# A change to a kernel

A Trainium2 kernel in raw Bass. Each change is traced through the code before it is run; then its result is given, and at the end why.

## The inputs

The reference program's inputs, by name, type and shape:

~~~text
x: float32 [128, 64, 128]
ctx_1024: float32 [128, 64, 128]
mask_1x1xSxS2_if1: int32 [1, 1, 64, 64]
mask_BxS2_if1: int32 [128, 64]
g_xattn: float32 [4]
g_ffn: float32 [4]
L0_xattn_Wq: float32 [128, 128]
L0_xattn_Wk: float32 [128, 128]
L0_xattn_Wv: float32 [128, 128]
L0_xattn_Wp: float32 [128, 128]
L0_xattn_bp: float32 [128]
L0_ffn_ln_gamma: float32 [128]
L0_ffn_ln_beta: float32 [128]
L0_ffn_router_w: float32 [8, 128]
L0_ffn_gate_up_w: float32 [8, 768, 128]
L0_ffn_down_w: float32 [8, 128, 384]
L0_ffn_shared_gate_up_w: float32 [256, 128]
L0_ffn_shared_down_w: float32 [128, 128]
L1_xattn_Wq: float32 [128, 128]
L1_xattn_bq: float32 [128]
L1_xattn_Wk: float32 [128, 128]
L1_xattn_bk: float32 [128]
L1_xattn_Wv: float32 [128, 128]
L1_xattn_bv: float32 [128]
L1_xattn_Wo: float32 [128, 128]
L1_xattn_bo: float32 [128]
L1_ffn_gate_w: float32 [8, 128]
L1_ffn_gate_b: float32 [8]
L1_ffn_rms_w: float32 [8]
L1_ffn_w1: float32 [8, 128, 256]
L1_ffn_b1: float32 [8, 256]
L1_ffn_w2: float32 [8, 256, 128]
L1_ffn_b2: float32 [8, 128]
L2_xattn_w_q: float32 [128, 128]
L2_xattn_w_k: float32 [128, 128]
L2_xattn_w_v: float32 [128, 128]
L2_xattn_w_o: float32 [128, 128]
L2_ffn_weight: float32 [128, 128]
L2_ffn_bias: float32 [128]
L3_xattn_Wq: float32 [16, 128, 8]
L3_xattn_bq: float32 [16, 8]
L3_xattn_Wk: float32 [16, 128, 8]
L3_xattn_bk: float32 [16, 8]
L3_xattn_Wv: float32 [16, 128, 8]
L3_xattn_bv: float32 [16, 8]
L3_xattn_Wo: float32 [128, 128]
L3_xattn_bo: float32 [128]
L3_ffn_router_w: float32 [8, 128]
L3_ffn_w1: float32 [8, 512, 128]
L3_ffn_b1: float32 [8, 512]
L3_ffn_w2: float32 [8, 128, 512]
L3_ffn_b2: float32 [8, 128]
~~~

## The kernel

This version passes the check below. Parts that the changes do not touch are left out, as marked.

~~~python
from contextlib import ExitStack
import numpy as np
import concourse.bass as bass
from concourse import mybir
F32 = mybir.dt.float32
F16 = mybir.dt.float16
BF16 = mybir.dt.bfloat16
F8 = mybir.dt.float8e4
I32 = mybir.dt.int32
ALU = mybir.AluOpType
ACT = mybir.ActivationFunctionType
AX = mybir.AxisListType.X
# ... lines 13 to 15 left out
TOK = BATCH * SEQ
TILES = TOK // P
LT = 4
CW = LT * P
CHUNKS = TILES // LT
NP = CHUNKS + 1
NK = CHUNKS + 2
NS = TILES + 2
NT = TILES + 1
# ... lines 25 to 30 left out
K0 = 4
# ... lines 32 to 38 left out
GT = 8
NG = TILES // GT
# ... lines 41 to 50 left out
def program(nc, a, out):
    xg = nc.dram_tensor("xg", (XROWS, XW), F32, kind="Internal").ap()
    yg = nc.dram_tensor("yg", (YROWS, D), F32, kind="Internal").ap()
    with ExitStack() as ctx:
# ... lines 55 to 62 left out
        x_sb = sb("x_sb", [P, (TILES + LT) * D])
# ... lines 64 to 132 left out
        tokc = sb("tokc", [P, TILES])
# ... lines 134 to 139 left out
        msel = sb("msel", [P, NG, 2, GT, E], BF16)
# ... lines 141 to 144 left out
        mpos = sb("mpos", [P, NG, 2, GT])
        posi = sb("posi", [P, NG, 2, GT], I32)
# ... lines 147 to 174 left out
        s_ps, s_max, s_sub, p_ok, t_ps, pt_ok, pv_ps, rd_ok, at_sb = map(
            sem, ("s_ps", "s_max", "s_sub", "p_ok", "t_ps", "pt_ok", "pv_ps", "rd_ok", "at_sb"))
# ... lines 177 to 199 left out
        CREDITED = [pt_ok, s_sub, t_ps, pv_ps, at_sb, y_ps, x_up, s_ps,
# ... lines 201 to 228 left out
        def _(sp):
# ... lines 230 to 233 left out
            x_tiles = x_sb[:, 0:TILES * D].rearrange("p (t d) -> p t d", d=D)
# ... lines 235 to 325 left out
            def experts(lay):
# ... lines 327 to 332 left out
                if lay == 0:
                    sp.wait_ge(m["sc_done"], 16 * 2 * TILES)
                else:
                    for k in range(4):
                        sp.wait_ge(m[f"sd{k}"], 16 * 2 * GT * (NG // 4))
# ... lines 338 to 370 left out
        def _(pool):
            e = pool
            for s in CREDITED:
                e.sem_inc(s, K0)
# ... lines 375 to 378 left out
            fill(x_sb[:, TILES * D:], 0.0)
# ... lines 380 to 396 left out
            assert n_init[0] == N_INIT
            def ln(ph, i, u):
                n = val(i, u, 1, ph * NP + 1)
                e.wait_ge(ln_mv, n)
                e.tensor_tensor(ve[:, :], mv[:, :, 1], eps[:, :], ALU.add).then_inc(ln_eps, 1)
                e.wait_ge(ln_eps, n)
                e.tensor_tensor(rstd[:, :], ve[:, :], mhalf[:, :], ALU.pow).then_inc(ln_rstd, 1)
            def rope(i, u, k, dst, cos, sin, done, j):
                e.wait_ge(q_ev, val(i, u, 5, j + 2))
                e.tensor_tensor(dst, dst, cos, ALU.mult).then_inc(rope1, 1)
                rot = kv_rot[:, :].rearrange("p (a b) -> p a b", b=cos.shape[-1])
                e.tensor_tensor(rot, rot, sin, ALU.mult).then_inc(rope1, 1)
                e.wait_ge(rope1, val(i, u, 4, 2 * k + 2))
                e.tensor_tensor(dst, dst, rot, ALU.add).then_inc(done, 1)
            def rope_k(i, u):
                rope(i, u, 0, v3(kT[:, :], 8), cosk[:, :].rearrange("p (a b) -> p a b", a=1).broadcast_to([P, 8, SEQ]),
                     sink[:, :].rearrange("p (a b) -> p a b", a=1).broadcast_to([P, 8, SEQ]), kt_ok, 0)
            def rope_v(i, u):
                rot = v3(kv_rot[:, :], 8)
                e.wait_ge(q_ev, val(i, u, 5, 4))
                e.tensor_tensor(v3(v32[:, :], 8), v3(v32[:, :], 8),
                                cosv[:, :].rearrange("p (a b) -> p a b", a=1).broadcast_to([P, 8, SEQ]), ALU.mult).then_inc(rope1, 1)
                e.tensor_tensor(rot, rot, sinv[:, :].rearrange("p (a b) -> p a b", a=1).broadcast_to([P, 8, SEQ]), ALU.mult)\
                    .then_inc(rope1, 1)
                e.wait_ge(rope1, val(i, u, 4, 4))
                if i is not None or u >= 2:
                    e.wait_ge(pv_ps, val(i, u - 1, LT, K0))
                for par in range(2):
                    rows_ = slice(64 * par, 64 * par + 64)
                    m = e.tensor_tensor(v2[rows_, u % 2, :, :].rearrange("p t (x y) -> p (t x) y", y=32)[:, :, DH * par:DH * par + DH],
                                    v3(v32[rows_, :], 64), v3(kv_rot[rows_, :], 64), ALU.add)
                m.then_inc(v_ok, 1)
                e.wait_ge(v_ok, val(i, u, 1, 1))
            def x_bias(lay, i, u):
                if lay == 2:
                    return
                e.wait_ge(ln_xn, val(i, u, 1, ATT[lay] * NP + 1))
                e.tensor_tensor(v3(xs(i, u, 0, LT), LT), v3(xs(i, u, 0, LT), LT),
                                gbo[:, :].rearrange("p (a d) -> p a d", a=1).broadcast_to([P, LT, D]), ALU.add).then_inc(x_b, 1)
            def y_sum(i, u):
                m = MO[0]
                e.wait_ge(m[f"yi{u % 2}"], 16 * (u // 2 + 1) if i is None else i * 16 + 16 * (u // 2 + 1))
                e.tensor_tensor(yin[u % 2][:, :, 0, :], yin[u % 2][:, :, 0, :], yin[u % 2][:, :, 1, :], ALU.add)\
                    .then_inc(m["y2"], 1)
            def attention(lay):
                if lay == 0:
                    rope_k(None, 0)
                if lay == 1:
                    y_sum(None, 0)
                    y_sum(None, 1)
                ln(ATT[lay], None, 0)
                if lay == 0:
                    rope_v(None, 0)
                    rope_k(None, 1)
                ln(ATT[lay], None, 1)
                if lay != 2:
                    e.wait_ge(gb_ok, lay - lay // 3 + 1)
                def turn(i, u):
                    if lay == 0:
                        rope_v(i, u + 1)
                    if lay == 1 and u + 2 < CHUNKS:
                        y_sum(i, u + 2)
                    if i is not None or u + 2 <= CHUNKS:
                        ln(ATT[lay], i, u + 2)
                    x_bias(lay, i, u)
                    if lay == 0:
                        rope_k(i, u + 2)
                turn(None, 0)
                turn(None, 1)
                with e.Fori(0, (CHUNKS - 4) // 2) as i:
                    turn(i, 2)
                    turn(i, 3)
                turn(None, CHUNKS - 2)
                turn(None, CHUNKS - 1)
            def attention_routed(lay):
                m = MO[lay]
                def norm(c):
                    b = (c % 2) * LT
                    e.wait_ge(m["mv"], c + 1)
                    e.tensor_scalar(mrstd[:, 0, b:b + LT], mmv[:, b:b + LT, 1], EPS, None, ALU.add).then_inc(m["ve"], 1)
# ... lines 477 to 505 stand in the diff
                    e.wait_ge(zero_done, 16)
                def norm(g):
                    e.wait_ge(m["mv"], g + 1)
                    if g >= 2:
                        e.wait_ge(m["xn"], g - 1)
                    if lay == 0:
                        e.tensor_scalar(mrstd[:, g % 2, :], mmv[:, :, 1], 1.0 + EPS, EPS * EPS, ALU.mult, ALU.add)\
                            .then_inc(m["ve"], 1)
                    else:
                        e.tensor_scalar(mrstd[:, g % 2, :], mmv[:, :, 1], EPS, None, ALU.add).then_inc(m["ve"], 1)
                    e.wait_ge(m["ve"], g + 1)
                    e.tensor_tensor(mrstd[:, g % 2, :], mrstd[:, g % 2, :],
                                    mhalf[:, 0:1].broadcast_to([P, GT]), ALU.pow).then_inc(m["rstd"], 1)
                def scatter(g):
                    e.wait_ge(m["seq"], MSTEPS[lay] * (g + 1))
                    for c in range(2):
                        for t in range(GT):
                            e.indirect_dma_start(
                                out=xg, out_offset=bass.IndirectOffsetOnAxis(ap=posi[:, g, c, t:t + 1], axis=0),
                                in_=gio[:, g % 2, t, :], in_offset=None, bounds_check=XROWS - 1)\
                                .then_inc(m["sc_done"], 16)
                norm(0)
                for g in range(NG):
                    if g + 1 < NG:
                        norm(g + 1)
                    scatter(g)
            def route1(i, u):
                f = FF[1]
                e.wait_ge(f["r_seq"], val(i, u, RSTEPS[1], 3))
                e.tensor_tensor(rs[:, 1, :], rs[:, 0, :], eps1[:, :], ALU.add).then_inc(f["r_act"], 1)
                e.wait_ge(f["r_act"], val(i, u, 2, 1))
                e.tensor_tensor(rs[:, 2, :], rs[:, 1, :], mhalf[:, :], ALU.pow).then_inc(f["r_act"], 1)
            def feed_forward(lay):
                ln(FFP[lay], None, 0)
                if lay == 1:
                    route1(None, 0)
                with e.Fori(0, CHUNKS // 2) as i:
                    for u in range(2):
                        ln(FFP[lay], i, u + 1)
                        if lay == 1:
                            route1(i, u + 1)
            def results_out(lay):
                m = MO[lay]
                for j in range(NB):
                    e.wait_ge(m["y_ok"], j + 1)
                    b = j % WBUF
                    for t in range(2):
                        e.indirect_dma_start(out=yg, out_offset=bass.IndirectOffsetOnAxis(ap=yidx[:, b, t:t + 1], axis=0),
                                             in_=ysb[:, b, t, :], in_offset=None, bounds_check=YROWS - 1)\
                            .then_inc(m[f"ys{b}"], 16)
                for b in range(WBUF):
                    e.wait_ge(m[f"ys{b}"], 32 * (NB // WBUF))
            attention(0)
            barrier(e, 0)
            dispatch(0)
            barrier(e, 1)
            results_out(0)
            barrier(e, 2)
            attention(1)
            barrier(e, 3)
            feed_forward(1)
            barrier(e, 4)
            attention(2)
            barrier(e, 5)
            feed_forward(2)
            barrier(e, 6)
            attention_routed(3)
            barrier(e, 7)
            results_out(3)
            barrier(e, 8)
            for u in range(CHUNKS):
                y = yfin[u % 4]
                e.wait_ge(MO[3][f"yi{u % 4}"], 16 * (u // 4 + 1))
                e.tensor_tensor(y[:, :, 0, :], y[:, :, 0, :], y[:, :, 1, :], ALU.add).then_inc(MO[3]["y2"], 1)
        @block.scalar
        def _(act):
            e = act
            e.wait_ge(init, N_INIT)
            e.wait_ge(const_in, 16 * N_CONST)
            e.dma_start(xg[E * REGION:, :], a["pads"][E * SLOT:, :]).then_inc(zero_done, 16)
            e.activation(tg[:, :], tg[:, :], ACT.Tanh).then_inc(setup, 1)
            def xt(ph, i, u):
                n = val(i, u, 1, ph * NP + 1)
                e.wait_ge(xt_ps, n)
                if i is not None or u >= 2:
# ... lines 591 to 593 left out
                    else:
                        e.wait_ge(FF[1]["up_ps"], val(i, u - 1, sum(GROUPS[1]), K0))
# ... lines 596 to 601 left out
            def k_out(lay, i, u):
# ... lines 603 to 605 left out
                if i is not None or u >= 2:
                    e.wait_ge(s_ps, val(i, u - 1, LT, K0 + lay * NS))
# ... lines 608 to 613 left out
            def v_out(lay, i, u):
# ... lines 615 to 622 left out
                if i is not None or u >= 2:
                    e.wait_ge(pv_ps, val(i, u - 1, LT, K0 + lay * TILES))
# ... lines 625 to 629 left out
            def q_out(lay, i, u):
                if i is not None or u >= 2:
                    e.wait_ge(s_ps, val(i, u - 1, LT, K0 + lay * NS))
                kw = {} if lay in (0, 2) else {"bias": vec[:, (8 if lay == 1 else 9):(9 if lay == 1 else 10)]}
                q_use(lay, i, u, QUSES[lay] - 1, qT[:, u % 2, :], scale=ATTN_SCALE, **kw)
            def exps(lay, i, u, s):
                e.wait_ge(s_sub, val(i, u, LT, K0 + lay * NS + s + 1))
                e.activation(sc[:, s % 2], sc[:, s % 2], ACT.Exp).then_inc(p_ok, 1)
            def p_high(lay, i, u, s):
                e.wait_ge(t_ps, val(i, u, LT, K0 + lay * NT + s + 1))
                e.wait_ge(pv_ps, val(i, u, LT, K0 + lay * TILES + s - 1))
                e.activation(pT[:, s % 2, :], psT[:, :], ACT.Copy).then_inc(pt_ok, 1)
            def inverse(lay, i, u):
                e.wait_ge(pv_ps, val(i, u, LT, K0 + lay * TILES + LT))
                e.wait_ge(at_sb, val(i, u, 1, K0 + lay * CHUNKS))
# ... lines 645 to 748 left out
            def feed_forward(lay):
# ... lines 750 to 753 left out
                def block_act(i, u, hb):
                    n = u * nb + hb
                    e.wait_ge(f["up_ps"], val(i, u, nb, K0 + hb + 1))
                    e.wait_ge(f["dn_ps"], val(i, u, nb, K0 + hb - 3))
# ... lines 758 to 770 left out
            def dispatch(lay):
# ... lines 772 to 796 left out
                for g in range(NG):
# ... lines 798 to 879 left out
        def _(pe):
# ... lines 881 to 883 left out
            def ln_t(ph, i, u):
                n = val(i, u, 1, ph * NP + 1)
                e.wait_ge(ln_xn, n)
                if ph in ATT and (i is not None or u >= 4):
                    e.wait_ge(x_up, val(i, u - 4, 1, K0 + ATT.index(ph) * CHUNKS + 1))
# ... lines 889 to 916 left out
            def scores(lay, i, u, s):
# ... lines 918 to 921 left out
                e.wait_ge(s_sub, val(i, u, LT, K0 + lay * NS + s))
# ... lines 923 to 940 left out
            def p_turn(lay, i, u, s):
                e.wait_ge(p_ok, val(i, u, LT, lay * NS + s + 1))
                e.wait_ge(pt_ok, val(i, u, LT, lay * NT + s + K0))
# ... lines 944 to 946 left out
            def weigh(lay, i, u, s):
                b = u % 2
                if s == 0:
                    v_ready(e, lay, i, u)
                    e.wait_ge(at_sb, val(i, u, 1, lay * CHUNKS + K0))
                e.wait_ge(pt_ok, val(i, u, LT, lay * NT + s + 1 + K0))
# ... lines 953 to 964 left out
                m.then_inc(pv_ps, 1)
# ... lines 966 to 973 left out
            def out_proj(lay, i, u):
                e.wait_ge(at_sb, val(i, u, 1, lay * CHUNKS + 1 + K0))
                if i is not None or u + 3 <= CHUNKS:
                    e.wait_ge(xt_sb, val(i, u + 3, 1, ATT[lay] * NP + 1))
                elif u >= 1:
                    e.wait_ge(x_up, val(i, u, 1, lay * CHUNKS + K0))
# ... lines 980 to 1017 left out
            def attention_routed(lay):
                m = MO[lay]
                def turn_x(c):
                    e.wait_ge(m["xn"], c + 1)
                    e.wait_ge(x_up, K0 + lay * CHUNKS + c + 2 if c + 2 <= CHUNKS else K0 + (lay + 1) * CHUNKS)
# ... lines 1023 to 1080 left out
                e.wait_ge(m["seq"], MSTEPS[lay] * (NG - 1) + 20)
                e.matmul(psO[:, 0:E], ones16[:, :], macc[:, lay // 3, NG % 2, :], start=True, stop=True).then_inc(m["cnt_ps"], 1)
# ... lines 1083 to 1091 left out
            def dispatch(lay):
# ... lines 1093 to 1136 left out
                for g in range(NG):
# ... lines 1138 to 1145 left out
                    if g + 1 < NG:
                        turn_x(g + 1, 0)
                        turn_x(g + 1, 1)
                e.wait_ge(m["seq"], MSTEPS[lay] * NG)
                e.matmul(psO[:, 0:E], ones16[:, :], macc[:, lay // 3, NG % 2, :], start=True, stop=True).then_inc(m["cnt_ps"], 1)
# ... lines 1151 to 1203 left out
            def feed_forward(lay):
                ph = FFP[lay]
                if lay == 2:
                    e.wait_ge(wq_ok, 8)
                    def quant_out(i, u):
                        e.wait_ge(q16_ok, val(i, u, 1, 1 + K0))
                        e.wait_ge(f16_ok, val(i, u, 1, K0))
# ... lines 1211 to 1221 left out
                def up(i, u, hb):
# ... lines 1223 to 1225 left out
                    e.wait_ge(f["act_ok"], val(i, u, nb, K0 + hb - 3))
                    e.matmul(psU[n % 4], w_ffn[:, hb * P:(hb + 1) * P], xT[:, u % 2, :], start=True, stop=True)\
                        .then_inc(f["up_ps"], 1)
                def down(i, u, hb):
                    n = u * nb + hb
                    y = psG[u % 2]
                    if hb == 0:
                        e.wait_ge(f["g_done"], val(i, u, 1, K0 - 1))
                    e.wait_ge(f["act_ok"], val(i, u, nb, K0 + hb + 1))
# ... lines 1235 to 1276 left out
        def _(dve):
# ... lines 1278 to 1323 left out
            def shift(lay, i, u, s):
                n = val(i, u, LT, lay * NS + s + 1)
                e.wait_ge(s_ps, val(i, u, LT, K0 + lay * NS + s + 1))
                e.wait_ge(t_ps, val(i, u, LT, K0 + lay * NT + s - 1))
# ... lines 1328 to 1331 left out
            def normalise(lay, i, u):
                e.wait_ge(rd_ok, val(i, u, 1, lay * CHUNKS + 1))
                e.wait_ge(y_ps, val(i, u, 1, K0 + lay * CHUNKS))
                e.tensor_tensor(aT[:, :], psO[:, :], rden[:, :], ALU.mult).then_inc(at_sb, 1)
            def x_update(lay, i, u):
                e.wait_ge(y_ps, val(i, u, 1, K0 + lay * CHUNKS + 1))
# ... lines 1338 to 1394 left out
            def attention_routed(lay):
# ... lines 1396 to 1404 left out
                def steps(g, first):
                    k = [MSTEPS[lay] * g + first]
# ... lines 1407 to 1491 left out
                for u in range(CHUNKS + 5):
# ... lines 1493 to 1496 left out
                    for s in range(LT):
# ... lines 1498 to 1520 left out
                        if s == 3:
# ... lines 1522 to 1525 left out
                            if u % 2 == 0 and 0 <= gn < NG:
# ... lines 1527 to 1537 left out
            def dispatch(lay):
# ... lines 1539 to 1645 left out
                for g in range(NG):
                    if g + 1 < NG:
# ... lines 1648 to 1655 left out
                    if g + 1 < NG:
# ... lines 1657 to 1742 left out
            def gating(i, u, part):
                f, total = FF[1], RSTEPS[1]
                k = [{0: 0, 1: 3, 2: 7}[part]]
                first = [True]
                def step(fn, *args):
                    if not first[0]:
                        e.wait_ge(f["r_seq"], val(i, u, total, k[0]))
                    first[0] = False
# ... lines 1751 to 1773 left out
            def feed_forward(lay):
                ph = FFP[lay]
                if lay == 2:
                    def quantise(i, u):
                        if i is not None or u >= 2:
                            e.wait_ge(f_ps, val(i, u - 1, 1, K0))
# ... lines 1780 to 1787 left out
                    with e.Fori(0, CHUNKS // 2) as i:
                        for u in range(2):
                            ln_stats(i, u + 1)
                            e.wait_ge(f_ps, val(i, u, 1, 1 + K0))
                            e.tensor_copy(y16[:, :], psY[:, :]).then_inc(f16_ok, 1)
                            e.wait_ge(f16_ok, val(i, u, 1, 1 + K0))
                            e.tensor_tensor(acc[:, :, :], v3(y16[:, :], LT), bias2[:, :].rearrange("p (a b) -> p a b", a=1)
                                            .broadcast_to([P, LT, D]), ALU.add).then_inc(fb_ok, 1)
                            e.wait_ge(fb_ok, val(i, u, 1, 1 + K0))
# ... lines 1797 to 1802 left out
                def combine1(i, u):
# ... lines 1804 to 1809 left out
                    e.wait_ge(f["dn_ps"], val(i, u, nb, K0 + nb))
                    e.wait_ge(f["g_done"], val(i, u, 1, K0))
# ... lines 1812 to 1847 left out
def kernel(**inputs):
# ... lines 1849 to 1867 left out
    arrays = {
# ... lines 1869 to 1876 left out
        "mask_bk": np.concatenate([arr("mask_BxS2_if1").reshape(TILES, 2, SEQ),
# ... lines 1878 to 1882 left out
        "tokc": 2 * np.arange(TOK, dtype=f32).reshape(TILES, P).T + 1,
# ... lines 1884 to 1928 left out
~~~

## The check

Each version is built for the chip and then run in the instruction-level simulator with its race detector on. The run must end, and the outputs must be finite and agree with the reference within bounds. A version can fail by a data race, a semaphore race, a deadlock, NaN or inf, wrong values, a read of memory that it has not written, or a refusal by the build. The simulator fills memory that was never written with NaN and refuses most reads of bytes that still belong to an earlier tile.

## Change 1, to the kernel above

~~~diff
--- before.py
+++ after.py
@@ -477,29 +477,40 @@
                     e.wait_ge(m["ve"], c + 1)
                     e.tensor_tensor(mrstd[:, 1, b:b + LT], mrstd[:, 0, b:b + LT],
                                     mhalf[:, 0:1].broadcast_to([P, LT]), ALU.pow).then_inc(m["rstd"], 1)
-                def scatter(g, c):
-                    if c == 0:
+                def scatter(k):
+                    g, c, t0 = k // 8, k // 4 % 2, 2 * (k % 4)
+                    if k % 8 == 0:
                         e.wait_ge(m["seq"], MSTEPS[lay] * (g + 1))
-                    for t in range(GT):
+                    for t in range(t0, t0 + 2):
                         e.indirect_dma_start(
                             out=xg, out_offset=bass.IndirectOffsetOnAxis(ap=posi[:, g, c, t:t + 1], axis=0),
                             in_=ring[g % 4][:, t, :], in_offset=None, bounds_check=XROWS - 1)\
                             .then_inc(m[f"sd{g % 4}"], 16)
+                def behind_weighing(u, s):
+                    k = 4 * (u - 6) + s - 3
+                    if k >= 0:
+                        e.wait_ge(pv_ps, K0 + lay * TILES + u * LT + s + 1)
+                        scatter(k)
                 ln(ATT[lay], None, 0)
                 ln(ATT[lay], None, 1)
                 e.wait_ge(gb_ok, lay - lay // 3 + 1)
-                for u in range(CHUNKS + 5):
+                for u in range(CHUNKS):
+                    behind_weighing(u, 0)
                     if u + 2 <= CHUNKS:
                         ln(ATT[lay], None, u + 2)
-                    if 2 <= u < CHUNKS + 2:
+                    if u >= 2:
                         norm(u - 2)
-                    if u < CHUNKS:
-                        x_bias(lay, None, u)
-                    if u >= 6 and u % 2 == 0:
-                        scatter((u - 6) // 2, 0)
-                    if u >= 7 and u % 2 == 1:
-                        scatter((u - 7) // 2, 1)
-                scatter(NG - 1, 1)
+                    x_bias(lay, None, u)
+                    behind_weighing(u, 1)
+                    behind_weighing(u, 2)
+                    behind_weighing(u, 3)
+                first = 4 * (CHUNKS - 6) - 3
+                norm(CHUNKS - 2)
+                for k in range(first, 8 * (NG - 3)):
+                    scatter(k)
+                norm(CHUNKS - 1)
+                for k in range(8 * (NG - 3), 8 * NG):
+                    scatter(k)
             def dispatch(lay):
                 m = MO[lay]
                 if lay == 0:
~~~

### Trace

1. The diff, in order, all in `attention_routed(lay)` on the Pool queue.
   - `scatter(g, c)` becomes `scatter(k)`: two indirect DMAs per call instead of eight. It touches `posi`, `ring[g % 4]`, `xg`, `m["seq"]` and `m[f"sd{g % 4}"]`.
   - New `behind_weighing(u, s)`: a wait on `pv_ps`, then `scatter(k)`.
   - The loop runs `range(CHUNKS)` instead of `range(CHUNKS + 5)`. One paced call comes before `ln(u + 2)` and three follow `x_bias`.
   - A new tail holds `norm(CHUNKS - 2)`, scatters up to `8 * (NG - 3)`, `norm(CHUNKS - 1)` and the remaining scatters.

2. Index decoding. `g, c, t0 = k // 8, k // 4 % 2, 2 * (k % 4)`.
   - k=0 gives g=0, c=0, t=0,1. k=3 gives t=6,7. k=4 gives c=1, t=0,1. k=7 gives c=1, t=6,7. k=8 gives g=1.
   - Eight calls of two DMAs make 16 per group, which equals the old 2·GT.
   - `posi` has shape `[P, NG, 2, GT]`, so every index is in range. The destination, source and bounds check keep their form.

3. Is every k issued exactly once? In the loop, k = 4(u−6)+s−3.
   - At u=6, s=0..2 give negative values and are skipped; s=3 gives 0.
   - At u=7, s=0..3 give 1,2,3,4. At u=8 they give 5..8.
   - The last trip, u=CHUNKS−1, s=3, gives 4·CHUNKS−28. `first = 4 * (CHUNKS - 6) - 3` is 4·CHUNKS−27, the next one.
   - `TILES = LT*CHUNKS = GT*NG` gives CHUNKS = 2·NG, so 8(NG−3) = 4·CHUNKS−24. The first tail loop issues three calls and the second 24, ending at 8·NG−1.
   - No call is lost or repeated. Each `sd` semaphore receives 16·2·GT·(NG/4), the value `experts` waits for.

4. Does every scatter still follow the routing result? `if k % 8 == 0` waits `MSTEPS[lay] * (g + 1)` on `seq`. k rises strictly on one in-order issuing queue, so the seven later calls of the group are issued behind that wait. This also covers c=1, which previously relied on the c=0 wait. The Trainium skill's DMA page says semaphore waits are held by the issuing sequencer before dispatch, which is the mechanism used here.

5. Was a blocking position moved earlier for `seq`? The old `scatter(g, 0)` stood at the end of turn u=6+2g. The new k=8g falls at 4(u−6)+s−3=8g, so u=6+2g, s=3: again the end of that turn, ahead of `ln(u + 3)`. For g=0 that is u=6; for g=1, u=8. The `seq` wait therefore holds back no `ln` or `norm` that it did not hold back before.

6. Is the new `pv_ps` threshold correct? `weigh` ends with `m.then_inc(pv_ps, 1)`, one per tile. `inverse` uses `K0 + lay * TILES + LT` for a finished first chunk. The new value `K0 + lay * TILES + u * LT + s + 1` means weigh(u,s) has completed. At lay=3, u=6, s=3 it is K0+3·TILES+28, the 28th weigh of the layer. K0 is the Pool's own credit, given once. The producer is one monotone sequence, so no second increment can satisfy the threshold ambiguously.

7. Can that wait form a cycle? At u≥7, `behind_weighing(u, 0)` precedes Pool's `ln(u+2)`, `norm(u-2)` and `x_bias(u)`.
   - weigh(u,0) waits `at_sb` for chunk u−1. `normalise(u-1)` waits `y_ps` for out_proj(u−2).
   - That out_proj waits `xt_sb` for chunk u+1. `ln(u+1)` was issued in Pool turn u−1.
   - With u=7: weigh(7,0) needs normalise(6), out_proj(5), x^T of chunk 8; `ln(8)` was in turn 6. This chain closes without anything behind the new wait.

8. The other half of that question: out_proj(u−1) waits `xt_sb` for chunk u+2, and `ln(u+2)` now stands behind weigh(u,0). If PE queued out_proj(u−1), or the `ln_t(u+2)` it needs, before weigh(u,0), the two would block each other. The PE turn order and the DVE turn order are left out. The printed waits do not force that order: weigh(u,0) depends on out_proj(u−2), not on out_proj(u−1). This stays a residual risk, not a shown cycle.

9. The s=1..3 waits come after `ln(u+2)`, `norm(u-2)` and `x_bias(u)`. They delay only turn u+1: `ln(u+3)`, `norm(u-1)`, `x_bias(u+1)`.
   - `x_bias(u+1)` is needed for x_update(u+1), far behind weigh(u,3).
   - `turn_x(u-1)` waits `x_up` to K0+lay·CHUNKS+u+1, so x_update(u), hence out_proj(u) and weigh(u,3), must be done anyway. Delaying `norm(u-1)` to weigh(u,3) cannot block that PE step in a new way.
   - `ln(u+3)` feeds out_proj(u), which follows weigh(u,3) through `at_sb`. Where `ln_t(u+3)` itself is queued is unseen.

10. At the end, `norm(CHUNKS-2)` waits behind weigh(CHUNKS−1,3). `turn_x(CHUNKS-2)` needs K0+(lay+1)·CHUNKS, x_up of the last chunk, so it already follows that weigh. The deferral closes.

11. Could slower scatters let `ring[g % 4]` be overwritten, or block its writer in a cycle? Group g finishes issuing at k=8g+7, u=8+2g, s=2. Group g+4 begins with chunk 2g+8, whose routed input follows x_update(2g+8), hence weigh(2g+8,3). Issue is not completion; the ring writer's `sd` wait is in left-out lines. If it waits there, the scatter needs nothing later than weigh(2g+8,2), so no cycle arises. Unfinished groups in the tail start at NG−4, whose slots have no later group.

12. `norm(CHUNKS-1)` now comes before scatter group NG−3, where it formerly followed its c=0 half. Did that `seq` wait protect `mrstd`? Buffer b=((CHUNKS−1)%2)·LT was last used by chunk CHUNKS−3, in group NG−2. `seq` of group NG−3 counts the routing steps of chunks CHUNKS−6 and CHUNKS−5, and this reuse need not rest on it. `m["mv"] >= c + 1` remains the gate.

13. Removed guards: `u + 2 <= CHUNKS` remains for `ln`; `if u < CHUNKS` is implied by the range; norm runs for 0..CHUNKS−3 in the loop and the last two in the tail, each once. No new operand or memory type appears.

14. Weighing: coverage, counts and data waits close. The riskiest new element is the `pv_ps` wait ahead of `ln(u + 2)`. The line that bears on it is `normalise`'s wait on `K0 + lay * CHUNKS`, which ties weigh(u,0) only to out_proj(u−2). A deadlock from unseen PE or DVE order is the main alternative; the forecast is a pass.

Verdict before the run: it passes the check (chance of passing: 70 in 100).

### Result

The version passed the check. It also gave the right result on a Trainium2 chip.

## Why change 1 passed

A near version deadlocked:

~~~text
DeadlockException: Deadlock detected!
simulate(): machine quiescent with 19 timeline(s) still parked — deadlock:
  core 0 I-2042: parked on SemWait { wait: SyncWait { sync_type: semaphore, id: 234, ant_name: Some("m_sd0_3"), wait_mode: sem_ge_imm, wait_value: Some(512), wait_reg: None }, receive_overhead_ns: 0 }
  core 0 I-21696: parked on SemWait { wait: SyncWait { sync_type: semaphore, id: 225, ant_name: Some("m_xl0_3"), wait_mode: sem_ge_imm, wait_value: Some(16), wait_reg: None }, receive_overhead_ns: 29 }
[cut]
~~~

From that version to this one:

~~~diff
--- before.py
+++ after.py
@@ -505,5 +505,5 @@
                     behind_weighing(u, 2)
                     behind_weighing(u, 3)
-                first = 4 * (CHUNKS - 6)
+                first = 4 * (CHUNKS - 6) - 3
                 norm(CHUNKS - 2)
                 for k in range(first, 8 * (NG - 3)):
~~~

Splitting `scatter(g, c)` into two-DMA calls makes completeness the easiest thing to lose: every k must be issued exactly once across the paced loop and the tail. The near version shows this. The message's 512 fits `16 * 2 * GT * (NG // 4)` with GT = 8 and NG = 8, hence CHUNKS = 16.

In the paced loop k = 4(u−6)+s−3, so the last call, at u = 15 and s = 3, issues k = 36. The near version starts its tail at `first = 4 * (CHUNKS - 6)`, which is 40. That also makes its first tail loop empty, since `8 * (NG - 3)` is 40. Calls 37, 38 and 39 are never made.

They are c = 1, t = 2..7 of group 4, whose semaphore is `sd{4 % 4}`, that is sd0. Six DMAs of 16 are missing, so sd0 stops at 416. The printed wait on `m_sd0_3` for 512, likely the one in `experts`, can never be met. The parked `m_xl0_3` wait is likely downstream of it.

The line `first = 4 * (CHUNKS - 6) - 3` starts the tail at 37, so the count reaches 512. The deciding rule comes from the code: total increments must reach the awaited value. The message shows the wait for 512 still parked. This version also gave the right result on the chip.

The trace in hindsight. Step 3 decided it: the last paced call is 4·CHUNKS−28, `first` is the next one, and three tail calls precede the final 24. With CHUNKS = 16 these are 36, 37, and 37 to 39, then 40 to 63. Step 8 left open whether unseen PE or DVE order could make the `pv_ps` wait ahead of `ln(u + 2)` block; the run ended, so no such cycle arose in it. Step 11 rested on the left-out ring writer's wait, and step 9 on the unseen place of `ln_t(u+3)`; no race or hang was reported for either.

To carry over. When a batch of DMAs is split into paced calls with a drain loop after, compute the last index the paced loop issues, check that the drain starts at the next one, and check that each completion semaphore still reaches its awaited total.
